# A change to a kernel

A Trainium2 kernel in Tile for eight cores. Each change is traced through the code before it is run; then its result is given, and at the end why.

## The inputs

From the reference program:

~~~python
kernel_name = 'mk_decoder_postln_d1_seqx_r8_ccca5e'
~~~

The reference program's inputs, by name, type and shape, before any split over the cores:

~~~text
x: bfloat16 [8, 128, 256]
fside_S2_0: bfloat16 [128]
ctx_2048: bfloat16 [8, 128, 256]
L0_attn_Wq: bfloat16 [256, 256]
L0_attn_bq: bfloat16 [256]
L0_attn_Bq: bfloat16 [16, 256]
L0_attn_Aq: bfloat16 [256, 16]
L0_attn_Wk: bfloat16 [256, 256]
L0_attn_bk: bfloat16 [256]
L0_attn_Bk: bfloat16 [16, 256]
L0_attn_Ak: bfloat16 [256, 16]
L0_attn_Wv: bfloat16 [256, 256]
L0_attn_bv: bfloat16 [256]
L0_attn_Bv: bfloat16 [16, 256]
L0_attn_Av: bfloat16 [256, 16]
L0_attn_Wo: bfloat16 [256, 256]
L0_attn_bo: bfloat16 [256]
L0_attn_Bo: bfloat16 [16, 256]
L0_attn_Ao: bfloat16 [256, 16]
L0_xattn_k: bfloat16 [16, 256]
L0_ffn_wg: bfloat16 [256, 8]
L0_ffn_w1: bfloat16 [8, 128, 256]
L0_ffn_w2: bfloat16 [8, 256, 128]
~~~

## The kernel

This version passes the check below.

~~~python
import concourse.bass as bass
import concourse.tile as tile
from concourse import mybir
from concourse.replica_groups import get_cc_xor_peer_info
F32 = mybir.dt.float32
BF = mybir.dt.bfloat16
ALU = mybir.AluOpType
ACTF = mybir.ActivationFunctionType
AX = mybir.AxisListType
ENG = mybir.EngineType
BIG = 1e30
EPS = 1e-5
def input_shard_spec():
    full = ("core_a", "core_b", "hbm")
    return {"x": (full, None, None), "ctx_2048": (full, None, None)}
def bcast(ap, axis, n):
    a = ap.unsqueeze(axis)
    shape = list(a.shape)
    shape[axis] = n
    return a.to_broadcast(shape)
def kernel(tc: tile.TileContext, ins: dict, outs: list) -> None:
    nc = tc.nc
    out = outs[0]
    pe, dve, act, pool, sp = nc.tensor, nc.vector, nc.scalar, nc.gpsimd, nc.sync
    with (
        tc.tile_pool(name="const", bufs=1) as cst,
        tc.tile_pool(name="ps", bufs=1, space=bass.MemoryType.PSUM) as psp,
        tc.manual_schedule(engines={ENG.PE, ENG.Activation, ENG.DVE, ENG.Pool, ENG.SP}),
    ):
        cnt = [0]
        def sb(shape, dtype=BF, name="t"):
            cnt[0] += 1
            return cst.tile(shape, dtype, name=f"{name}{cnt[0]}", tag=f"{name}{cnt[0]}")
        def ps(b, shape, dtype=F32):
            cnt[0] += 1
            return psp.tile(shape, dtype, name=f"ps{cnt[0]}", tag=f"bank{b}")
        def flip(t):
            a = t[:]
            return bass.AP(a.tensor, a.offset + 127, [list(a.ap[0]), [128, 2], [-1, 128]])
        def halves(ap):
            return ap.rearrange("p (c l) -> p c l", c=2)
        every = sb([128, 8, 256], BF, "every")
        x_sb = sb([128, 256], BF, "x")
        W = {n: sb([128, 2, 256], BF, "W" + n) for n in "qkvo"}
        Bqk = sb([64, 256], BF, "Bqk")
        At = [sb([128, 2, 64], BF, "A" + n) for n in "qk"]
        AzT = sb([128, 2, 256], BF, "AzT")
        uT = sb([128, 128], BF, "uT")
        Bv = sb([128, 256], BF, "Bv")
        Bo = sb([128, 256], BF, "Bo")
        Av = sb([128, 2, 128], BF, "Av")
        Ao = sb([128, 2, 128], BF, "Ao")
        bvo = sb([128, 2, 2], BF, "bvo")
        ident = sb([128, 128], BF, "ident")
        nident = sb([128, 128], BF, "nident")
        warm = sb([128, 256], BF, "warm")
        dve.memset(warm[:], 0.0)
        for t in range(2):
            dve.memset(At[t][:], 0.0)
        dve.memset(AzT[64:128], 0.0)
        dve.memset(uT[64:128, :], 1.0)
        dve.memset(Av[:], 0.0)
        dve.memset(Bv[:], 0.0)
        wv = lambda n: ins[f"L0_attn_W{n}"].rearrange("(c p) d -> p c d", p=128)
        aw = lambda n: ins[f"L0_attn_A{n}"].rearrange("(c p) r -> p c r", p=128)
        brow = lambda n: ins[f"L0_attn_b{n}"][:].unsqueeze(0)
        bcol = lambda n: ins[f"L0_attn_b{n}"].rearrange("(c p) -> p c", p=128)
        def dup_b(eng, t, n):
            src = ins[f"L0_attn_B{n}"][:, :]
            eng.dma_start(Bqk[32 * t:32 * t + 32, :], bass.AP(src.tensor, src.offset, [[0, 2], [256, 16], [1, 256]]))
        kap = ins["L0_xattn_k"][:, :]
        T = sb([128, 16, 256], BF, "T")
        kz = sb([1, 384], BF, "kz")
        ctx = sb([128, 256], BF, "ctx")
        c8 = nc.dram_tensor("c8", [8, 16, 256], BF, kind="Internal")
        w1 = sb([128, 8, 256], BF, "w1")
        x1r = sb([128, 8, 256], BF, "x1r")
        w2 = sb([128, 8, 2, 128], BF, "w2")
        wg = sb([128, 2, 8], BF, "wg")
        skip = sb([128, 1], BF, "skip")
        vones = sb([128, 16, 17], BF, "vones")
        ctxr = sb([128, 256], BF, "ctxr")
        sp.dma_start(x_sb[:], ins["x"].rearrange("b s d -> (b s) d"))
        act.dma_start(W["q"][:], wv("q"))
        dup_b(pool, 1, "k")
        dup_b(pool, 0, "q")
        pool.memset(ident[:], 1.0)
        pool.affine_select(out=ident[:], in_=ident[:], pattern=[[1, 128]], compare_op=ALU.is_equal,
                           fill=0.0, base=0, channel_multiplier=-1)
        sp.dma_start(W["k"][:], wv("k"))
        sp.dma_start(At[1][:, :, 32:48], aw("k"))
        act.dma_start(At[0][:, :, 0:16], aw("q"))
        act.preload_act_table_set("exp_and_friends")
        pool.dma_start(AzT[64:65, 0, :], brow("q"))
        pool.dma_start(AzT[64:65, 1, :], brow("k"))
        sp.dma_start(Av[:, :, 0:16], aw("v"))
        sp.dma_start(W["v"][:], wv("v"))
        pool.dma_start(Bv[0:16, :], ins["L0_attn_Bv"][:, :])
        sp.dma_start(ctx[:], ins["ctx_2048"].rearrange("b s d -> (b s) d"))
        sp.dma_start(W["o"][:], wv("o"))
        w2v = ins["L0_ffn_w2"].rearrange("e (p s) h -> p e s h", s=2)
        def late_loads():
            pool.dma_start(skip[:], ins["fside_S2_0"][:].unsqueeze(1))
            pool.dma_start(Ao[:, :, 32:48], aw("o"))
            pool.dma_start(Bo[32:48, :], ins["L0_attn_Bo"][:, :])
            pool.dma_start(wg[:], ins["L0_ffn_wg"].rearrange("(c p) e -> p c e", p=128))
            pool.memset(vones[:], 1.0)
            sp.dma_start(bvo[:, 0, :], bcol("v"))
            sp.dma_start(c8[:, :, :], ins["ctx_2048"].rearrange("b (h i) d -> (b i) h d", i=8))
            sp.dma_start(bvo[:, 1, :], bcol("o"))
            sp.dma_start(w1[:], ins["L0_ffn_w1"].rearrange("e h d -> h e d"))
            sp.dma_start(T[:, 1:8, :], bass.AP(kap.tensor, kap.offset + 129, [[1, 128], [256, 7], [1, 256]]))
            sp.dma_start(kz[:, 128:384], kap[0:1, 0:256])
            sp.dma_start(w2[:, 4:8], w2v[:, 4:8])
            sp.dma_start(T[:, 8:16, :], bass.AP(kap.tensor, kap.offset + 129 + 256 * 7, [[1, 128], [256, 8], [1, 256]]))
            kzap = kz[:]
            sp.dma_start(T[:, 0, :], bass.AP(kzap.tensor, kzap.offset + 1, [list(kzap.ap[0]), [1, 128], [1, 256]]))
            c8ap = c8[:, :, :]
            def load_x1r(a, n):
                for h2 in range(2):
                    sp.dma_start(x1r[64 * h2:64 * h2 + 64, a:a + n, :].rearrange("p a l -> p (a l)"),
                                 bass.AP(c8ap.tensor, c8ap.offset + 2048 * h2 + 256 * a, [[0, 8], [4096, 8], [1, 256 * n]]))
            load_x1r(0, 2)
            load_x1r(2, 6)
        dve.memset(kz[:], 0.0)
        eo = sb([128, 2], F32, "eo")
        dve.reduce_sum(eo[:], ident[:].rearrange("p (a b d) -> p b a d", b=2, d=16), axis=AX.XY)
        nlo = sb([128, 1], F32, "nlo")
        dve.tensor_scalar(nlo[:], eo[:, 1:2], -1.0, None, ALU.mult)
        epst = sb([128, 1], F32, "eps")
        dve.memset(epst[:], EPS)
        def warmup(b, n, w=128):
            pw = ps(b, [128, 256])
            for _ in range(n):
                pe.matmul(pw[:, 0:w], warm[:, 0:128], warm[:, 0:w], start=True, stop=True)
        def transposes(b, src, n=2):
            p = ps(b, [128, n, 128], BF)
            for c in range(n):
                pe.transpose(p[:, c, :], src(c), ident[:])
            return p
        warmup(7, 8, 256)
        p = transposes(0, lambda c: x_sb[:, c * 128:(c + 1) * 128])
        xT = sb([128, 2, 128], BF, "xT")
        dve.tensor_copy(xT[:], p[:])
        warmup(7, 3)
        WT = {n: sb([128, 2, 256], BF, "WT" + n) for n in "qkvo"}
        CR = sb([128, 3, 128], BF, "CR")
        ia = ident[:]
        ident_r = bass.AP(ia.tensor, ia.offset + 127, [list(ia.ap[0]), [-1, 128]])
        for j in range(3):
            dve.tensor_scalar(CR[:, j, :], ident_r, float(j == 1), -1.0 / 256, ALU.mult, ALU.add)
        CRr = [CR[:, 1:3, :].rearrange("p a b -> p (a b)"), CR[:, 0:2, :].rearrange("p a b -> p (a b)")]
        CI = sb([128, 128], BF, "CI")
        dve.tensor_scalar(CI[:], ident[:], -1.0 / 256, None, ALU.add)
        dve.memset(Ao[:], 0.0)
        dve.memset(Bo[:], 0.0)
        late_loads()
        def wtrans(b, n):
            p = ps(b, [128, 2, 256], BF)
            for oc in range(2):
                for dc in range(2):
                    pe.transpose(p[:, dc, oc * 128:(oc + 1) * 128], W[n][:, oc, dc * 128:(dc + 1) * 128], ident[:])
                yield p
        def atrans(b, t):
            p = ps(b, [64, 2, 128], BF)
            for c in range(2):
                pe.transpose(p[:, c, :], At[t][:, c, :], ident[:])
            act.mul(AzT[0:64, t, :], p[:].rearrange("p c o -> p (c o)"), 0.5)
        p = list(wtrans(1, "q"))[0]
        act.copy(WT["q"][:], p[:])
        wk_ = wtrans(2, "k")
        pbt = ps(3, [128, 2, 64], BF)
        for c in range(2):
            pe.transpose(pbt[:, c, :], Bqk[:, c * 128:(c + 1) * 128], ident[0:64, 0:64])
        next(wk_)
        pwk = next(wk_)
        BT = sb([128, 2, 64], BF, "BT")
        dve.tensor_copy(BT[:], pbt[:])
        for t in (0, 1):
            dve.tensor_copy(At[t][:, :, 32 * t + 16:32 * t + 32], At[t][:, :, 32 * t:32 * t + 16])
        dve.tensor_scalar(nident[:], ident[:], -1.0, None, ALU.mult)
        dve.tensor_copy(WT["k"][:], pwk[:])
        pu = ps(5, [64, 128])
        for c in range(2):
            pe.matmul(pu[:], BT[:, c, :], xT[:, c, :], start=c == 0, stop=c == 1)
        uhi = sb([64, 128], BF, "uhi")
        dve.tensor_copy(uhi[:], pu[:])
        dve.scalar_tensor_tensor(uT[0:64, :], uhi[:], nlo[0:64, :], pu[:], ALU.mult, ALU.add)
        atrans(4, 0)
        atrans(6, 1)
        qT = sb([128, 2, 128], BF, "qT")
        kEO = sb([128, 2, 2, 128], BF, "kEO")
        pq = ps(0, [128, 2, 128])
        pk = [ps(1, [128, 128]), ps(3, [128, 128])]
        dst = {"q": [pq[:, 0, :], pq[:, 1, :]], "k": [pk[0][:], pk[1][:]]}
        ids = [ident[:], ident[:]]
        def lora_t(b, A, rhs, evac):
            p = ps(b, [128, 256])
            for c in range(2):
                pe.matmul(p[:] if rhs is CRr else p[:, c * 128:(c + 1) * 128], A[:, c, :], rhs[c], start=c == 0, stop=c == 1)
            AT = sb([128, 256], BF, "AT")
            evac(AT[:], p[:])
            return AT
        D = [slice(dc * 128, dc * 128 + 128) for dc in range(2)]
        def merged_w(p, n, dc, rhs, first):
            for oc in range(2):
                pe.matmul(p if rhs is CRr else p[:, oc * 128:(oc + 1) * 128], W[n][:, oc, D[dc]], rhs[oc],
                          start=first and oc == 0, stop=False)
        def merged_b(p, B, dc, AT, last):
            pe.matmul(p, B[:, D[dc]], AT[:], start=False, stop=last)
        def proj(n):
            for oc in range(2):
                O = slice(oc * 128, oc * 128 + 128)
                for dc in range(2):
                    pe.matmul(dst[n][oc], WT[n][:, dc, O], xT[:, dc, :], start=dc == 0 and (oc == 0 or n == "k"), stop=False)
        proj("q")
        proj("k")
        act.copy(flip(ctxr), halves(ctx[:]))
        ATv = lora_t(5, Av, ids, lambda o, p: act.mul(o, p, 0.5))
        for t, n in ((1, "k"), (0, "q")):
            for oc in range(2):
                O = slice(oc * 128, oc * 128 + 128)
                pe.matmul(dst[n][oc], AzT[:, t, O], uT[:], start=False, stop=oc == 1 or n == "k")
        for c in range(2):
            dve.tensor_tensor(kEO[:, c], bcast(pk[c][:], 1, 2), bcast(eo[:], 2, 128), ALU.mult)
        act.copy(qT[:], pq[:])
        pct = transposes(4, lambda c: ctxr[:, c * 128:(c + 1) * 128])
        pwv = ps(7, [128, 2, 256])
        for dc in range(2):
            merged_w(pwv[:, dc], "v", dc, ids, dc == 0)
        for dc in range(2):
            merged_b(pwv[:, dc], Bv, dc, ATv, dc == 1)
        act.copy(WT["v"][:], pwv[:])
        cT = sb([128, 2, 128], BF, "cT")
        dve.tensor_copy(cT[:], pct[:])
        w1T = sb([128, 2, 8, 128], BF, "w1T")
        w2T = sb([128, 8, 2, 128], BF, "w2T")
        m2 = sb([128, 8], F32, "m2")
        def w1put(p, j, e):
            for dc in range(2):
                pe.transpose(p[:, dc, j, :], w1[:, e, D[dc]], ident[:])
        def w1evac(eng, p, e):
            eng(w1T[:, :, e:e + 2, :], p)
        def w2put(p, j, e):
            for s in range(2):
                pe.transpose(p[:, j, s, :], w2[:, e, s, :], ident[:])
        def w2evac(eng, p, j, e):
            if eng is act:
                act.activation(w2T[:, e], p[:, j], ACTF.Identity, bias=m2[:, e:e + 1])
            else:
                dve.tensor_scalar(w2T[:, e], p[:, j], m2[:, e:e + 1], None, ALU.add)
        mx = sb([128, 4, 4], BF, "mx")
        PT = sb([128, 4, 4, 128], BF, "PT")
        pS = [ps(b, [128, 4, 128]) for b in (2, 6, 0, 5)]
        R = [slice(32 * r, 32 * r + 32) for r in range(4)]
        def scores(c):
            for r in range(4):
                pe.matmul(pS[r][:, 2 * c:2 * c + 2, :], qT[R[r], c, :], kEO[R[r], c, :, :], start=c == 0, stop=c == 1,
                          tile_position=(32 * r, 0))
        scores(0)
        scores(1)
        def rmax(r):
            dve.reduce_max(mx[:, r, :], pS[r][:], axis=AX.X)
        pST = {}
        def st(rs):
            for r, b in rs:
                pST[r] = ps(b, [128, 4, 128])
            for j in range(4):
                for r, _ in rs:
                    pe.matmul(pST[r][:, j, :], kEO[R[r], j // 2, j % 2, :], qT[R[r], j // 2, :],
                              start=j == 0, stop=False, tile_position=(32 * r, 0))
        def submax(r):
            for j in range(4):
                pe.matmul(pST[r][:, j, :], mx[:, r, j:j + 1].to_broadcast([128, 128]), nident[:], start=False, stop=j == 3)
        def expo(r):
            act.activation(PT[:, r, :, :], pST[r][:], ACTF.Exp, scale=0.25)
        def av(r):
            for c in range(2):
                for b in range(2):
                    j = 2 * c + b
                    pe.matmul(pav(r)[:, j, :], PT[:, r, j, :], vones[:, 8 * c + 2 * r + b, :], start=j == 0, stop=j == 3)
        def half3(c, b):
            pe.matmul(pST3[c][:, b, :], kEO[R[3], c, b, :], qT[R[3], c, :], start=b == 0, stop=False, tile_position=(96, 0))
        def submax3(c):
            for b in range(2):
                j = 2 * c + b
                pe.matmul(pST3[c][:, b, :], mx[:, 3, j:j + 1].to_broadcast([128, 128]), nident[:], start=False, stop=b == 1)
            act.activation(PT[:, 3, 2 * c:2 * c + 2, :], pST3[c][:], ACTF.Exp, scale=0.25)
        rmax(0)
        st(((0, 3), (1, 1)))
        pv = ps(4, [128, 256])
        for c in range(2):
            pe.matmul(pv[:, c * 128:(c + 1) * 128], bvo[:, 0, c:c + 1].to_broadcast([128, 128]), ident[:], start=c == 0, stop=False)
        for dc in range(2):
            pe.matmul(pv[:], xT[:, dc, :], WT["v"][:, dc, :], start=False, stop=dc == 1)
        act.copy(vones[:, :, 0:16], pv[:].rearrange("p (h d) -> p h d", d=16))
        submax(0)
        expo(0)
        pST[2] = ps(7, [128, 4, 128])
        pST3 = [ps(b, [128, 2, 128]) for b in (2, 4)]
        for j in range(4):
            pe.matmul(pST[2][:, j, :], kEO[R[2], j // 2, j % 2, :], qT[R[2], j // 2, :], start=j == 0, stop=False,
                      tile_position=(64, 0))
            half3(j // 2, j % 2)
        rmax(1)
        submax(1)
        expo(1)
        pw0 = ps(6, [128, 2, 2, 128], BF)
        for u in range(2):
            w1put(pw0, u, u)
        rmax(2)
        submax(2)
        expo(2)
        for c in range(2):
            dve.reduce_max(mx[:, 3, 2 * c:2 * c + 2], pS[3][:, 2 * c:2 * c + 2], axis=AX.X)
        submax3(0)
        gsum = sb([128, 16], F32, "gsum")
        dve.reduce_sum(gsum[:], ident[:].rearrange("p (a b) -> p a b", b=8), axis=AX.X)
        m16 = sb([128, 2, 8], F32, "m16")
        dve.reduce_sum(m16[:], ident[:].rearrange("p (a b i) -> p a i b", a=2, i=8), axis=AX.X)
        bof = sb([128, 2], F32, "bof")
        dve.tensor_copy(bof[:], bvo[:, 1, :])
        ATo = lora_t(0, Ao, CRr, lambda o, p: dve.tensor_scalar(o, p, 0.5, None, ALU.mult))
        submax3(1)
        crep = sb([128, 2, 16, 8, 8], BF, "crep")
        for c in range(2):
            pool.tensor_copy(crep[:, c].rearrange("p h j i -> p (h j) i"), bcast(cT[:, c, :], 2, 8))
        pool.dma_start(w2[:, 0:4], w2v[:, 0:4])
        Rwp = sb([128, 8, 128], BF, "Rwp")
        pool.memset(Rwp[:], 0.0)
        def causal(hs):
            pool.affine_select(out=T[:, hs, 0:128], in_=T[:, hs, 0:128], pattern=[[0, hs.stop - hs.start], [1, 128]],
                               compare_op=ALU.is_ge, fill=0.0, base=-127, channel_multiplier=1)
        causal(slice(1, 8))
        skf = sb([128, 1], F32, "skf")
        pool.tensor_copy(skf[:], skip[:])
        avg = sb([128, 1], BF, "avg")
        pool.memset(avg[:], -1.0 / 256)
        Gs = sb([128, 16, 8], BF, "Gs")
        pool.tensor_scalar(Gs[:], bcast(gsum[:], 2, 8), skf[:], None, ALU.mult)
        causal(slice(8, 16))
        pwo = [ps(b, [128, 256]) for b in (5, 0)]
        pa01 = ps(3, [128, 2, 4, 17])
        pa = {r: ps(b, [128, 4, 17]) for r, b in ((2, 1), (3, 7))}
        def pav(r):
            return pa01[:, r] if r < 2 else pa[r][:]
        av(0)
        av(1)
        av(2)
        merged_w(pwo[0][:], "o", 0, CRr, True)
        merged_b(pwo[0][:], Bo, 0, ATo, True)
        av(3)
        merged_w(pwo[1][:], "o", 1, CRr, True)
        merged_b(pwo[1][:], Bo, 1, ATo, True)
        xTb = sb([128, 2, 128], BF, "xTb")
        for c in range(2):
            act.activation(xTb[:, c, :], xT[:, c, :], ACTF.Identity, bias=bof[:, c:c + 1])
        act.copy(WT["o"][:, 0], pwo[0][:])
        poT = [ps(2, [128, 128]), ps(4, [128, 128])]
        OC = [slice(0, 128), slice(128, 256)]
        def residual(oc):
            for c in range(2):
                pe.matmul(poT[oc][:], CRr[c][:, OC[oc]], xTb[:, c, :], start=c == 0, stop=False)
        pwg = ps(1, [128, 2, 8])
        for d in range(2):
            for c in range(2):
                pe.matmul(pwg[:, d, :], (CI[:] if c == d else CR[:, 0, :]), wg[:, c, :], start=d == 0 and c == 0,
                          stop=d == 1 and c == 1)
        residual(0)
        residual(1)
        act.preload_act_table_set("abs_reciprocal_sqrt_and_small")
        a_sb = sb([128, 2, 4, 32], BF, "a")
        rec = {r: sb([128, 4], F32, "rec") for r in range(4)}
        def recip(r):
            dve.reciprocal(rec[r][:], pav(r)[:, :, 16])
        def normalise(r):
            dve.tensor_tensor(a_sb[:, :, r, :].rearrange("p c (b d) -> p c b d", d=16),
                              pav(r)[:, :, 0:16].rearrange("p (c b) d -> p c b d", b=2),
                              bcast(rec[r][:].rearrange("p (c b) -> p c b", b=2), 3, 16), ALU.mult)
        recip(0)
        recip(1)
        recip(2)
        normalise(0)
        normalise(1)
        normalise(2)
        recip(3)
        normalise(3)
        wgc = sb([128, 2, 2, 8], BF, "wgc")
        dve.tensor_copy(wgc[:, :, 0, :], pwg[:])
        dve.tensor_copy(WT["o"][:, 1], pwo[1][:])
        dve.tensor_tensor(wgc[:, :, 1, :], pwg[:], wgc[:, :, 0, :], ALU.subtract)
        pairm = sb([128, 8], F32, "pairm")
        dve.tensor_tensor(pairm[:], gsum[:, 0:8], gsum[:, 8:16], ALU.add)
        pat = transposes(3, lambda c: a_sb[:, c].rearrange("p r e -> p (r e)"))
        aT = sb([128, 2, 128], BF, "aT")
        dve.tensor_copy(aT[:], pat[:])
        w1evac(dve.tensor_copy, pw0[:], 0)
        pw23 = ps(7, [128, 2, 4, 128], BF)
        w1put(pw23, 0, 4)
        w1put(pw23, 1, 5)
        pw1 = ps(1, [128, 2, 2, 128], BF)
        w1put(pw1, 0, 2)
        w1put(pw1, 1, 3)
        for c in range(2):
            for oc in range(2):
                pe.matmul(poT[oc][:], WT["o"][:, c, OC[oc]], aT[:, c, :], start=False, stop=c == 1)
        w1put(pw23, 2, 6)
        w1put(pw23, 3, 7)
        pda = ps(0, [128, 4, 2, 128], BF)
        w2put(pda, 0, 4)
        w2put(pda, 1, 5)
        vT = [sb([128, 128], BF, "vT") for _ in range(2)]
        dve.tensor_copy(vT[0][:], poT[0][:])
        act.copy(vT[1][:], poT[1][:])
        w1evac(act.copy, pw1[:], 2)
        z1 = transposes(5, lambda c: vT[c][:])
        w2put(pda, 2, 6)
        w2put(pda, 3, 7)
        pdb = ps(6, [128, 4, 2, 128], BF)
        w2put(pdb, 0, 0)
        z1v = z1[:].rearrange("p c l -> p (c l)")
        def sumsq(p, name):
            junk = sb(list(p.shape), BF, name + "j")
            ss = sb([128, 1], F32, name + "s")
            act.activation(junk[:], p, ACTF.Square, scale=1.0 / 16, accum_out=ss[:])
            return ss
        def rstd(ss, bias, name):
            rs = sb([128, 1], F32, name + "r")
            act.activation(rs[:], ss[:], ACTF.Abs_reciprocal_sqrt, bias=bias)
            return rs
        ss1 = sumsq(z1v, "ln1")
        rs1 = rstd(ss1, epst[:], "ln1")
        rm = sb([128, 8], BF, "rm")
        y1 = sb([128, 256], BF, "y1")
        act.mul(rm[:], pairm[:], rs1[:])
        act.mul(flip(y1), z1[:], rs1[:])
        KV = sb([128, 2, 16, 8, 8], BF, "KV")
        def kvmul(hh, c, eng=dve):
            v = lambda t: t.rearrange("p (a h) j i -> p a h j i", a=2)[:, :, 4 * hh:4 * hh + 4]
            eng.tensor_tensor(v(KV[:, c]), v(crep[:, c]), v(bcast(vT[c][:].rearrange("p (h i) -> p h i", i=8), 2, 8)),
                              ALU.mult)
        kvmul(0, 0)
        kvmul(0, 1)
        kvmul(1, 0)
        kvmul(1, 1, pool)
        sel = sb([128, 2, 8, 8], BF, "sel")
        pool.tensor_copy(sel[:], bcast(m16[:], 2, 8))
        w2s = sb([128, 8, 128], BF, "w2s")
        pool.tensor_tensor(w2s[:], w2[:, :, 0, :], w2[:, :, 1, :], ALU.add)
        Z = sb([128, 8, 256], BF, "Z")
        py = {}
        def conv(b, g):
            py[g] = ps(b, [128, 2, 256])
            for c in range(2):
                for u in range(2):
                    for h2 in range(2):
                        h = 8 * h2 + 2 * g + u
                        pe.matmul(py[g][64 * h2:64 * h2 + 64, u, 128 * c:256], KV[:, c, h].rearrange("p j i -> p (j i)"),
                                  T[:, h, 0:256 - 128 * c], start=u == 0 and c == 0, stop=u == 1 and c == 1,
                                  tile_position=(0, 64 * h2))
        def evacy(g):
            yb = sb([128, 2, 256], BF, "yb")
            act.copy(yb[:], py[g][:])
            return yb
        def gatez(g, yb=None, us=((0, 2),)):
            for a, b in us:
                S = slice(2 * g + a, 2 * g + b)
                dve.tensor_tensor(Z[:, S, :], (yb or py[g])[:, a:b], x1r[:, S, :], ALU.mult)
        def isum(g, us=((0, 1),)):
            for uu in us:
                for c, u in [(c, u) for c in range(2) for u in uu]:
                    pr = 2 * g + u
                    pe.matmul(px[c][:], Z[:, pr, D[c]], Rwp[:, pr, :], start=False, stop=pr == 7)
        def plus(t, first):
            for c in range(2):
                pe.matmul(px[c][:], t[:, D[c]], ident[:], start=first, stop=False)
        conv(3, 0)
        conv(1, 1)
        conv(2, 2)
        prr = ps(5, [128, 8])
        pe.matmul(prr[:], sel[:].rearrange("p a j i -> p (a j i)"), rm[:], start=True, stop=True)
        conv(4, 3)
        gatez(0)
        sk = sb([128, 256], BF, "sk")
        yb1 = evacy(1)
        yb2 = evacy(2)
        yb3 = evacy(3)
        dve.tensor_tensor(sk[:], y1[:], ctx[:], ALU.mult)
        a = Rwp[:]
        dve.tensor_tensor(bass.AP(a.tensor, a.offset, [list(a.ap[0]), [136, 8], [64, 2], [1, 8]]),
                          bcast(gsum[:].rearrange("p (a j) -> p a j", j=8), 1, 8),
                          bcast(bcast(prr[:], 2, 2), 3, 8), ALU.mult)
        gatez(1, yb1)
        pg = ps(3, [128, 256])
        pe.matmul(pg[:], Gs[:].rearrange("p a b -> p (a b)"), sk[:], start=True, stop=True)
        px = [ps(b, [128, 128]) for b in (1, 5)]
        plus(y1, True)
        isum(0)
        gatez(2, yb2)
        sks = sb([128, 256], BF, "sks")
        dve.tensor_tensor(sks[:], pg[:], ctx[:], ALU.mult)
        gatez(3, yb3, ((0, 1), (1, 2)))
        isum(1)
        isum(2)
        plus(sks, False)
        pm = ps(2, [128, 8])
        def means(es):
            for e in es:
                pe.matmul(pm[:, e:e + 1], w2s[:, e, :], avg[:], start=e == 0, stop=e == 7)
        isum(3, ((0,),))
        means(range(3))
        isum(3, ((1,),))
        means(range(3, 8))
        w1evac(act.copy, pw23[:, :, 0:2], 4)
        w1evac(dve.tensor_copy, pw23[:, :, 2:4], 6)
        pool.memset(every[:], 0.0)
        xT2 = [sb([128, 128], BF, "xT2") for _ in range(2)]
        act.copy(xT2[0][:], px[0][:])
        dve.tensor_copy(xT2[1][:], px[1][:])
        pz = [ps(b, [128, 128]) for b in (3, 4)]
        def centre():
            for c in range(2):
                for d in range(2):
                    pe.matmul(pz[d][:], (CI[:] if c == d else CR[:, 2 - 2 * c, :]), xT2[c][:], start=c == 0, stop=c == 1)
        w2put(pdb, 1, 1)
        w2put(pdb, 2, 2)
        w2put(pdb, 3, 3)
        centre()
        pgate = ps(1, [128, 8])
        for c in range(2):
            for j in range(2):
                pe.matmul(pgate[:], xT2[c][:], wgc[:, c, j, :], start=c == 0 and j == 0, stop=c == 1 and j == 1)
        pf = [ps(b, [128, 128]) for b in (7, 5)]
        for d in range(2):
            for c in range(2):
                pe.matmul(pf[d][:], xT2[c][:], (CI[:] if c == d else CR[:, 0, :]), start=c == 0, stop=False)
        z2T = [sb([128, 128], BF, "z2T") for _ in range(2)]
        act.copy(m2[:], pm[:])
        w2evac(act, pda, 0, 4)
        dve.tensor_copy(z2T[0][:], pz[0][:])
        act.copy(z2T[1][:], pz[1][:])
        w2evac(act, pda, 1, 5)
        w2evac(act, pda, 2, 6)
        w2evac(act, pda, 3, 7)
        m8 = sb([128, 2, 8], F32, "m8")
        dve.memset(m8[:, 1, :], 3.0e38)
        sq = sb([128, 2, 128], BF, "sq")
        for c in range(2):
            pool.tensor_tensor(sq[:, c, :], z2T[c][:], z2T[c][:], ALU.mult)
        hT = sb([128, 8, 128], BF, "hT")
        ph = [ps(b, [128, 2, 128]) for b in (4, 3, 2)]
        def hid(g, u, dc):
            pe.matmul(ph[g][:, u, :], w1T[:, dc, 2 * g + u, :], z2T[dc][:], start=u == 0 and dc == 0, stop=False)
        ph.append(ps(1, [128, 2, 128]))
        dve.max(m8[:, 0, :], pgate[:])
        w2evac(dve, pdb, 0, 0)
        g2 = sb([128, 8], F32, "g2")
        dve.match_replace(g2[:], m8[:, :, 0:4], pgate[:], -3.0e38)
        neg = sb([128, 8], BF, "neg")
        dve.tensor_scalar(neg[:], g2[:], -3.0e38, -BIG, ALU.not_equal, ALU.mult)
        def hidden(g, us=(0, 1)):
            for u in us:
                for dc in range(2):
                    hid(g, u, dc)
        def mask(g):
            for u in range(2):
                e = 2 * g + u
                pe.matmul(ph[g][:, u, :], neg[:, e:e + 1].to_broadcast([128, 128]), ident[:], start=False, stop=u == 1)
        hidden(0)
        hidden(1)
        for e in range(1, 4):
            w2evac(dve, pdb, e, e)
        hidden(2)
        eps3 = sb([128, 1], F32, "eps3")
        def relu(g):
            H = hT[:, 2 * g:2 * g + 2, :]
            if g % 2 == 0:
                act.activation(H, ph[g][:], ACTF.Relu)
            else:
                dve.tensor_scalar(H, ph[g][:], 0.0, None, ALU.max)
        mask(0)
        relu(0)
        mask(1)
        relu(1)
        mask(2)
        relu(2)
        hidden(3)
        mask(3)
        relu(3)
        def output(c, es):
            for e in es:
                rhs = w2T[:, e].rearrange("h s p -> h p s")[:, 64 * c:64 * c + 64]
                pe.matmul(pf[c][:], hT[:, e, :], rhs, start=False, stop=e == 7)
        output(0, (0, 1))
        output(1, (0, 1))
        output(0, (2, 3, 4, 5))
        output(1, (2,))
        output(0, (6, 7))
        pss = ps(0, [128, 1])
        for c in range(2):
            pe.matmul(pss[:], sq[:, c, :], avg[:], start=c == 0, stop=c == 1)
        dve.tensor_scalar(eps3[:], pss[:], -EPS, EPS * EPS, ALU.mult, ALU.add)
        output(1, range(3, 8))
        y3 = sb([128, 256], BF, "y3")
        with tc.collective(replica_groups=[list(range(8))], shared_outs=[every[:]], sems=1) as cc:
            ss3 = sumsq(pf[0][:], "ln3")
            dve.tensor_tensor(ss3[:], ss3[:], eps3[:], ALU.add)
            rs3 = rstd(sumsq(pf[1][:], "ln3"), ss3[:], "ln3")
            act.mul(y3[:, 0:128], pf[0][:], rs3[:])
            dve.tensor_scalar(y3[:, 128:256], pf[1][:], rs3[:], None, ALU.mult)
            sp.dma_start(out[0, :, :], y3[:])
            (recv,) = cc.sems
            for arm in tc.SwitchCoreId([ENG.Pool], n=128):
                rank = arm.logical % 8
                if rank:
                    peer = get_cc_xor_peer_info(arm.logical, rank)
                    cc.remote_dma(every[:, rank, :], y3[:], remote_sem=recv, pid=peer.peer_pid,
                                  routing_id=peer.peer_routing_id, dma_engine_mask=peer.peer_dma_mask)
                else:
                    cc.wait_entry_barrier(synchronizes=[every[:]])
                    total = 0
                    for r in range(1, 8):
                        total += bin(get_cc_xor_peer_info(arm.logical + r, r).peer_dma_mask).count("1")
                    cc.wait_inc(recv, total, acquire=[every[:]])
        sp.dma_start(out[1:8, :, :].rearrange("b s d -> s b d"), every[:, 1:8, :])
~~~

## The check

Each version is built for the chip and then run in the instruction-level simulator with its race detector on. The run must end, and the outputs must be finite and agree with the reference within bounds. A version can fail by a data race, a semaphore race, a deadlock, NaN or inf, wrong values, a read of memory that it has not written, or a refusal by the build. The simulator fills memory that was never written with NaN and refuses most reads of bytes that still belong to an earlier tile. Tile gives a tile its slot at its first write; tiles of one tag take their slots in the order in which the code first writes them, while other ready work may be reordered; a deadlock over slots is found when the kernel is built.

## Change 1, to the kernel above

~~~diff
--- before.py
+++ after.py
@@ -127,6 +127,8 @@
         dve.reduce_sum(eo[:], ident[:].rearrange("p (a b d) -> p b a d", b=2, d=16), axis=AX.XY)
         nlo = sb([128, 1], F32, "nlo")
         dve.tensor_scalar(nlo[:], eo[:, 1:2], -1.0, None, ALU.mult)
+        m8 = sb([128, 2, 8], F32, "m8")
+        dve.memset(m8[:, 1, :], 3.0e38)
         epst = sb([128, 1], F32, "eps")
         dve.memset(epst[:], EPS)
         def warmup(b, n, w=128):
@@ -336,17 +338,23 @@
         pool.tensor_copy(skf[:], skip[:])
         avg = sb([128, 1], BF, "avg")
         pool.memset(avg[:], -1.0 / 256)
-        Gs = sb([128, 16, 8], BF, "Gs")
-        pool.tensor_scalar(Gs[:], bcast(gsum[:], 2, 8), skf[:], None, ALU.mult)
+        sel = sb([128, 2, 8, 8], BF, "sel")
+        pool.tensor_copy(sel[:], bcast(m16[:], 2, 8))
         causal(slice(8, 16))
         pwo = [ps(b, [128, 256]) for b in (5, 0)]
         pa01 = ps(3, [128, 2, 4, 17])
-        pa = {r: ps(b, [128, 4, 17]) for r, b in ((2, 1), (3, 7))}
+        pa2 = ps(1, [128, 84])
+        pwg = pa2[:, 68:84].rearrange("p (c e) -> p c e", c=2)
+        pa = {2: pa2[:, 0:68].rearrange("p (j d) -> p j d", j=4), 3: ps(7, [128, 4, 17])[:]}
         def pav(r):
-            return pa01[:, r] if r < 2 else pa[r][:]
+            return pa01[:, r] if r < 2 else pa[r]
         av(0)
         av(1)
         av(2)
+        for d in range(2):
+            for c in range(2):
+                pe.matmul(pwg[:, d, :], (CI[:] if c == d else CR[:, 0, :]), wg[:, c, :], start=d == 0 and c == 0,
+                          stop=d == 1 and c == 1)
         merged_w(pwo[0][:], "o", 0, CRr, True)
         merged_b(pwo[0][:], Bo, 0, ATo, True)
         av(3)
@@ -361,11 +369,6 @@
         def residual(oc):
             for c in range(2):
                 pe.matmul(poT[oc][:], CRr[c][:, OC[oc]], xTb[:, c, :], start=c == 0, stop=False)
-        pwg = ps(1, [128, 2, 8])
-        for d in range(2):
-            for c in range(2):
-                pe.matmul(pwg[:, d, :], (CI[:] if c == d else CR[:, 0, :]), wg[:, c, :], start=d == 0 and c == 0,
-                          stop=d == 1 and c == 1)
         residual(0)
         residual(1)
         act.preload_act_table_set("abs_reciprocal_sqrt_and_small")
@@ -384,40 +387,38 @@
         normalise(1)
         normalise(2)
         recip(3)
+        wgc = sb([128, 2, 2, 8], BF, "wgc")
+        dve.tensor_copy(wgc[:, :, 0, :], pwg)
         normalise(3)
-        wgc = sb([128, 2, 2, 8], BF, "wgc")
-        dve.tensor_copy(wgc[:, :, 0, :], pwg[:])
+        dve.tensor_tensor(wgc[:, :, 1, :], pwg, wgc[:, :, 0, :], ALU.subtract)
         dve.tensor_copy(WT["o"][:, 1], pwo[1][:])
-        dve.tensor_tensor(wgc[:, :, 1, :], pwg[:], wgc[:, :, 0, :], ALU.subtract)
         pairm = sb([128, 8], F32, "pairm")
         dve.tensor_tensor(pairm[:], gsum[:, 0:8], gsum[:, 8:16], ALU.add)
         pat = transposes(3, lambda c: a_sb[:, c].rearrange("p r e -> p (r e)"))
         aT = sb([128, 2, 128], BF, "aT")
         dve.tensor_copy(aT[:], pat[:])
         w1evac(dve.tensor_copy, pw0[:], 0)
+        Gs = sb([128, 16, 8], BF, "Gs")
+        dve.tensor_scalar(Gs[:], bcast(gsum[:], 2, 8), skf[:], None, ALU.mult)
         pw23 = ps(7, [128, 2, 4, 128], BF)
         w1put(pw23, 0, 4)
-        w1put(pw23, 1, 5)
         pw1 = ps(1, [128, 2, 2, 128], BF)
         w1put(pw1, 0, 2)
         w1put(pw1, 1, 3)
         for c in range(2):
             for oc in range(2):
                 pe.matmul(poT[oc][:], WT["o"][:, c, OC[oc]], aT[:, c, :], start=False, stop=c == 1)
+        w1put(pw23, 1, 5)
         w1put(pw23, 2, 6)
         w1put(pw23, 3, 7)
         pda = ps(0, [128, 4, 2, 128], BF)
-        w2put(pda, 0, 4)
-        w2put(pda, 1, 5)
         vT = [sb([128, 128], BF, "vT") for _ in range(2)]
         dve.tensor_copy(vT[0][:], poT[0][:])
         act.copy(vT[1][:], poT[1][:])
         w1evac(act.copy, pw1[:], 2)
         z1 = transposes(5, lambda c: vT[c][:])
-        w2put(pda, 2, 6)
-        w2put(pda, 3, 7)
-        pdb = ps(6, [128, 4, 2, 128], BF)
-        w2put(pdb, 0, 0)
+        for j in range(3):
+            w2put(pda, j, 4 + j)
         z1v = z1[:].rearrange("p c l -> p (c l)")
         def sumsq(p, name):
             junk = sb(list(p.shape), BF, name + "j")
@@ -443,8 +444,6 @@
         kvmul(0, 1)
         kvmul(1, 0)
         kvmul(1, 1, pool)
-        sel = sb([128, 2, 8, 8], BF, "sel")
-        pool.tensor_copy(sel[:], bcast(m16[:], 2, 8))
         w2s = sb([128, 8, 128], BF, "w2s")
         pool.tensor_tensor(w2s[:], w2[:, :, 0, :], w2[:, :, 1, :], ALU.add)
         Z = sb([128, 8, 256], BF, "Z")
@@ -522,18 +521,17 @@
             for c in range(2):
                 for d in range(2):
                     pe.matmul(pz[d][:], (CI[:] if c == d else CR[:, 2 - 2 * c, :]), xT2[c][:], start=c == 0, stop=c == 1)
-        w2put(pdb, 1, 1)
-        w2put(pdb, 2, 2)
-        w2put(pdb, 3, 3)
+        w2put(pda, 3, 7)
+        pdb = ps(6, [128, 4, 2, 128], BF)
+        w2put(pdb, 0, 0)
         centre()
         pgate = ps(1, [128, 8])
         for c in range(2):
             for j in range(2):
                 pe.matmul(pgate[:], xT2[c][:], wgc[:, c, j, :], start=c == 0 and j == 0, stop=c == 1 and j == 1)
+        for e in range(1, 4):
+            w2put(pdb, e, e)
         pf = [ps(b, [128, 128]) for b in (7, 5)]
-        for d in range(2):
-            for c in range(2):
-                pe.matmul(pf[d][:], xT2[c][:], (CI[:] if c == d else CR[:, 0, :]), start=c == 0, stop=False)
         z2T = [sb([128, 128], BF, "z2T") for _ in range(2)]
         act.copy(m2[:], pm[:])
         w2evac(act, pda, 0, 4)
@@ -542,8 +540,6 @@
         w2evac(act, pda, 1, 5)
         w2evac(act, pda, 2, 6)
         w2evac(act, pda, 3, 7)
-        m8 = sb([128, 2, 8], F32, "m8")
-        dve.memset(m8[:, 1, :], 3.0e38)
         sq = sb([128, 2, 128], BF, "sq")
         for c in range(2):
             pool.tensor_tensor(sq[:, c, :], z2T[c][:], z2T[c][:], ALU.mult)
@@ -553,7 +549,6 @@
             pe.matmul(ph[g][:, u, :], w1T[:, dc, 2 * g + u, :], z2T[dc][:], start=u == 0 and dc == 0, stop=False)
         ph.append(ps(1, [128, 2, 128]))
         dve.max(m8[:, 0, :], pgate[:])
-        w2evac(dve, pdb, 0, 0)
         g2 = sb([128, 8], F32, "g2")
         dve.match_replace(g2[:], m8[:, :, 0:4], pgate[:], -3.0e38)
         neg = sb([128, 8], BF, "neg")
@@ -568,9 +563,10 @@
                 pe.matmul(ph[g][:, u, :], neg[:, e:e + 1].to_broadcast([128, 128]), ident[:], start=False, stop=u == 1)
         hidden(0)
         hidden(1)
-        for e in range(1, 4):
+        for c in range(2):
+            pe.matmul(pf[c][:], z2T[c][:], ident[:], start=True, stop=False)
+        for e in range(4):
             w2evac(dve, pdb, e, e)
-        hidden(2)
         eps3 = sb([128, 1], F32, "eps3")
         def relu(g):
             H = hT[:, 2 * g:2 * g + 2, :]
@@ -582,11 +578,16 @@
         relu(0)
         mask(1)
         relu(1)
+        hidden(2)
         mask(2)
         relu(2)
+        pss = ps(0, [128, 1])
+        for c in range(2):
+            pe.matmul(pss[:], sq[:, c, :], avg[:], start=c == 0, stop=c == 1)
         hidden(3)
         mask(3)
         relu(3)
+        dve.tensor_scalar(eps3[:], pss[:], -EPS, EPS * EPS, ALU.mult, ALU.add)
         def output(c, es):
             for e in es:
                 rhs = w2T[:, e].rearrange("h s p -> h p s")[:, 64 * c:64 * c + 64]
@@ -594,13 +595,9 @@
         output(0, (0, 1))
         output(1, (0, 1))
         output(0, (2, 3, 4, 5))
-        output(1, (2,))
+        output(1, (2, 3))
         output(0, (6, 7))
-        pss = ps(0, [128, 1])
-        for c in range(2):
-            pe.matmul(pss[:], sq[:, c, :], avg[:], start=c == 0, stop=c == 1)
-        dve.tensor_scalar(eps3[:], pss[:], -EPS, EPS * EPS, ALU.mult, ALU.add)
-        output(1, range(3, 8))
+        output(1, range(4, 8))
         y3 = sb([128, 256], BF, "y3")
         with tc.collective(replica_groups=[list(range(8))], shared_outs=[every[:]], sems=1) as cc:
             ss3 = sumsq(pf[0][:], "ln3")
~~~

### Trace

1. The hunks, in order.
- Hunk 1: `m8` and its memset of `m8[:, 1, :]` move up to the early DVE section.
- Hunk 2: on Pool, `Gs` leaves and `sel` enters. `pa[2]` and `pwg` merge into one bank-1 tile, `pa2` [128, 84] fp32. The `pwg` matmuls move to just after `av(2)`.
- Hunk 3: the old `pwg` tile of bank 1 and its matmuls go.
- Hunk 4: the `wgc` copies move around `normalise(3)`; `Gs` is made on DVE; `w1put(pw23, 1, 5)` moves after the `poT` matmuls; only three `w2put` into `pda` (bank 0) follow `z1`; the early `pdb` goes.
- Hunk 5: the old `sel` goes.
- Hunk 6: `w2put(pda, 3, 7)` and `pdb` (bank 6) are put around `centre()`; the `pf` seed matmuls go.
- Hunks 7-8: the old `m8` and the early `w2evac(dve, pdb, 0, 0)` go.
- Hunk 9: a new `pf` seed from `z2T`; `w2evac` runs over four experts; `hidden(2)` moves later.
- Hunks 10-11: `pss` and `eps3` move earlier; the expert order of `output(1, ...)` is regrouped.

2. `m8`. Does anything overwrite or read it before its time? Each `sb` call has its own tag, so no slot is shared. The row `m8[:, 1, :]` is set once, `dve.max(m8[:, 0, :], pgate[:])` fills the other, and `match_replace` reads both. All three are on DVE, with Tile making the waits. No byte is missing.

3. `sel` on Pool. It reads `m16`, which `dve.reduce_sum(m16[:], ...)` writes above, before `ATo`. The reader is the `prr` matmul, far below. Shapes: `bcast(m16[:], 2, 8)` is [128, 2, 8, 8], equal to `sel`. DVE reaches `m16` after `submax3(0)` in the code, with no need of anything later on Pool. Good.

4. `pa2` layout. Row: 84 × 4 = 336 bytes, within one 2 KiB bank. `pa2[:, 0:68]` becomes [128, 4, 17]; 4 × 17 = 68. `pa2[:, 68:84]` becomes [128, 2, 8]; 16 columns. The ranges are disjoint. `pav(r)` now returns `pa[r]` unindexed, and both dict entries are already access patterns, the second through `ps(7, [128, 4, 17])[:]`. `recip(2)` takes `[:, :, 16]`, in range.

5. Written-bits in bank 1. Could the `start` of `pwg` spoil `av(2)`?
- `av(2)`: j=0 starts; j=1 and 2 overwrite cleared columns; j=3 stops. Its sums are complete, because each j is a single matmul into its own 17 columns.
- `pwg` d=0, c=0 starts: the Trainium skill's PSUM page says this clears the bits of the whole bank but leaves the data. Columns 0-67 keep their values, and no later matmul adds to them.
- d=0, c=1 adds to columns 68-75. d=1, c=0 has no start; the bits of columns 76-83 are clear, so it overwrites. d=1, c=1 adds and stops.
The values of both parts are right.

6. Bank 1 between engines. PE writes `pwg` before any reader in code order: `recip(2)`, `normalise(2)` and the two `wgc` operations come later on DVE. The tile is one tensor, so Tile orders same-bank accesses of two engines. The next bank-1 tile, `pw1`, waits for those DVE reads; they need `av(3)` through `recip(3)`, which PE issues before `pw1`. `wg`, `CI` and `CR` have writers much earlier: the Pool DMA in `late_loads` and DVE. No cycle.

7. `wgc`. The first copy goes to `wgc[:, :, 0, :]`, then `normalise(3)`, then the subtract with one PSUM input and one SBUF input, which is the allowed count. `pwo[1]` is evacuated one operation later, before `pat` needs `aT`. Fine.

8. `Gs` on DVE: can it hang? It reads `gsum` (DVE) and `skf` (Pool). Before `skf`, Pool has `crep` (needs `cT`, early DVE), a DMA, memsets, and `causal(slice(1, 8))`, which needs the `T` load on SP. Those SP loads depend on no DVE work later than the memsets. DVE may stand idle but Pool will arrive. The operand is an fp32 [128, 1] scalar and the output [128, 16, 8] matches. The reader `pg` comes later.

9. `pw23`. PE order is now puts of 4, then experts 2 and 3 into `pw1`, then four `poT` matmuls, then 5, 6, 7. The `poT` matmuls wait on `WT["o"]` and `aT`, both on engines that do not wait for `pw23`. All four columns j=0..3 are written before `w1evac(..., 4)` and `w1evac(..., 6)`. Closed.

10. `pda`, bank 0. Its predecessor `pwo[1]` is read by `dve.tensor_copy(WT["o"][:, 1], ...)`. The loop writes j=0, 1, 2 with experts 4, 5, 6; the late put writes j=3 with expert 7. `w2evac(act, pda, 0, 4)` and its three partners come after all four in the code. Written fully, 4 × 2 × 128 bf16 = 2 KiB.

11. `pdb`, bank 6. Its predecessor `pw0` was evacuated by `w1evac(dve.tensor_copy, pw0[:], 0)`. The put for expert 0 precedes `centre()`, and experts 1-3 follow `pgate`. DVE's loop `for e in range(4)` reads them after `neg`. PE's `mask(0)` waits on `neg`, which precedes that loop on DVE, so there is no circle. `m2` comes from ACT after `pm`, independent.

12. The `pf` seed: are the values the same? Before, `pf[d]` summed `xT2[c]`ᵀ times the centring matrix. Now it is `z2T[c]`ᵀ times `ident`. `pz[d]` is that centring applied from the left: `CI` on the diagonal, and off it `CR[:, 2, :]` or `CR[:, 0, :]`, both a flat -1/256 because `float(j == 1)` is 0 there. Each is symmetric, so the new seed is the transpose of `pz`, rounded to bf16. Index `c` covers hidden columns `128c..128c+127` in both. The loss is one bf16 rounding of the residual, no larger than that of `y3`.

13. `pf` flags and banks. Each `pf[c]` gets `start=True, stop=False` over all 128 columns; `output` adds until e=7. Bank 7's predecessor `pw23` is read before; bank 5's `px[1]` is read by the `xT2[1]` copy. Experts for c=1: (0, 1), (2, 3), (4..7), each once, 7 last. For c=0: 0-7.

14. `hidden(2)` and `ph`. `ph[2]` in bank 2 waits on `pm`, read by `act.copy(m2[:], pm[:])`. It is now written after mask(1), followed by `mask(2)`, `relu(2)`. `ph[3]` in bank 1 follows `pgate`, whose DVE reads are done before `neg`. Order holds.

15. `pss`, bank 0. First write waits for the ACT evacuations of `pda`, which precede `relu(0)` on ACT and need only PE work issued earlier. `sq` comes from Pool, after `z2T`. `eps3` on DVE follows `relu(3)`, whose PE work `hidden(3)`, `mask(3)` follows `pss`; nothing waits backward. `ss3` reads `eps3` afterwards.

16. Weighing. Every moved tile has its writer before its reader, and no bank order closes a loop. The riskiest new access is the `pwg` start inside the tile that still holds `av(2)`; it closes on `start=d == 0 and c == 0` clearing bits only, with no further add to columns 0-67. The rounding in the `pf` seed is the second concern and is small. The forecast is a pass.

Verdict before the run: it passes the check (chance of passing: 90 in 100).

### Result

The version passed the check.

## Why change 1 passed

A near version read memory that it had not written, or went out of bounds:

~~~text
concourse.bass_interp.WorkerFailure: Worker process crashed during simulation: 1 (exit code 1), 2 (exit code 1), 3 (exit code 1), 4 (exit code 1), 5 (exit code 1), 6 (exit code 1), 7 (exit code 1), 8 (exit code 1)
Worker 1 raised RuntimeError: Attempt to read data for psum tensor ps149_638 (id: 58) accessed memory that's potentially conflicting with
- ps134_579 (line 36, id: 49)
(The other workers' errors are in this exception's `raised`, and on stderr.)
~~~

From that version to this one (the hunks that bear on the fault; 6 others are left out):

~~~diff
--- before.py
+++ after.py
@@ -579,9 +579,14 @@
         mask(1)
         relu(1)
+        hidden(2)
         mask(2)
         relu(2)
+        pss = ps(0, [128, 1])
+        for c in range(2):
+            pe.matmul(pss[:], sq[:, c, :], avg[:], start=c == 0, stop=c == 1)
         hidden(3)
         mask(3)
         relu(3)
+        dve.tensor_scalar(eps3[:], pss[:], -EPS, EPS * EPS, ALU.mult, ALU.add)
         def output(c, es):
             for e in es:
~~~

The riskiest place is `ph[2]` in bank 2. Its mask matmuls carry `start=False`, so they rely on `hidden(2)` having opened the group through `start=u == 0 and dc == 0`. This version removes `hidden(2)` from after the `w2evac` loop but puts it back after `relu(1)`, directly before `mask(2)`.

The near version lacks that call; the hunk above adds it, along with the `pss` and `eps3` lines, which do not touch bank 2. There `mask(2)` was the first write to `ph[2]`. Counting the creations after `pm`, `ps134` in the message, in this version's order: two `xT2`, two `pz`, `pdb`, `pgate`, two `pf`, two `z2T`, `sq`, `hT`, three `ph`, which is 15, so `ph[2]` is `ps149`. Both tiles have tag `bank2`. The message names exactly these two: an accumulating matmul read bytes still holding `pm`.

The deciding rule comes from the message and the PSUM page together: a matmul without `first_mm` adds where the bit is set. `pm` set the bits of columns 0 to 7, and `ph[2][:, 0, :]` covers them. On a chip the near version would, by that page, add onto the means there and lose the first-layer product of experts 4 and 5; not run.

In the kernel before the change, `hidden(2)` stood ahead of `mask(0)`.

The trace in hindsight. The forecast was right. Step 14 decided the place the near version breaks: `hidden(2)` is "now written after mask(1), followed by `mask(2)`". It did not quote the `start` flags that make this order necessary. Step 16 ranked the `pwg` start inside `pa2` as riskiest; the near version's message does not concern it. Step 7 has one slip: `pat` does not need `aT`, since `aT` is copied from `pat`; the later evacuation of `pwo[1]` is harmless because the `poT` matmuls that read it wait for it. In step 12 the size of the rounding, "no larger than that of `y3`", was an estimate; the pass shows it stays within the check's bounds. The pass also settles the simulator side of steps 5 and 15: the shared `pa2` bank and the earlier `pss` gave no wrong value, race or deadlock.

To carry over. When a call that opens a PSUM accumulation group is moved, check that it survives exactly once and still precedes every `start=False` matmul of that group, since the bank may hold an earlier tile's data and set bits.
